# A change to a kernel

A Trainium2 kernel in raw Bass. Each change is traced through the code before it is run; then its result is given, and at the end why.

## The inputs

From the reference program:

~~~python
kernel_name = 'mk_gnn_ffn_d2_gnn_r16_1f936d'
~~~

The reference program's inputs, by name, type and shape:

~~~text
x: float32 [625, 512]
src: int32 [20000]
dst: int32 [20000]
L0_gnn_W_conv: float32 [512, 128]
L0_gnn_b_conv: float32 [128]
L0_gnn_W_lin: float32 [128, 512]
L0_gnn_b_lin: float32 [512]
L0_ffn_Wa: float32 [3, 160, 160]
L0_ffn_ba: float32 [3, 160]
L0_ffn_Ws: float32 [3, 160, 160]
L0_ffn_bs: float32 [3, 160]
L1_gnn_W: float32 [3, 512, 512]
L1_gnn_b: float32 [3, 512]
L1_ffn_Wr: float32 [15, 512]
L1_ffn_br: float32 [15]
L1_ffn_W1: float32 [16, 512, 2048]
L1_ffn_b1: float32 [16, 2048]
L1_ffn_W2: float32 [16, 2048, 512]
L1_ffn_b2: float32 [16, 512]
~~~

## The kernel

This version passes the check below. Parts that the changes do not touch are left out, as marked.

~~~python
from contextlib import ExitStack
import numpy as np
import concourse.bass as bass
from concourse import mybir
F32 = mybir.dt.float32
BF16 = mybir.dt.bfloat16
F16 = mybir.dt.float16
I32 = mybir.dt.int32
U32 = mybir.dt.uint32
ALU = mybir.AluOpType
ACT = mybir.ActivationFunctionType
AX = mybir.AxisListType
N_NODES, DIM, N_EDGES = 625, 512, 20000
NCH = 5
NC = N_NODES // NCH
KD = DIM // 128
HALF = (N_NODES + 1) // 2
NPAD = 2 * HALF
HALVES = ((0, HALF), (HALF, N_NODES))
EPS = 1e-5
ET = N_EDGES // NC
RUNS = 5
RUN_TILES = ET // RUNS
RING = 4
GROUPS = RUN_TILES // RING
PACK = 4096.0
HIGH_BIAS = RUN_TILES * NC / 2 / PACK
GE = 160
GH = GE // 2
NF = 5
RESULT = 100
NE, HID = 16, 2048
MH = HID // 128
SA, SB_ = 64, 32
SLOTS = SA + SB_
MORE = (N_NODES - 1) // SLOTS
MAX_PAIRS = NE // 2 + -(-MORE // 2)
TAB = 2 * MAX_PAIRS
ROUND = 12582912.0
def build(nc, x, src, dst, Wconv, bconv, Wlin, blin, Wa, ba, Ws, bs, Wg, bg, Wr, br, W1, b1, W2, b2, out):
    ctx = ExitStack()
    with ctx:
        ctx.enter_context(nc.allow_non_contiguous_dma(reason="small bias columns"))
        def sb(name, shape, dt=F32):
            return ctx.enter_context(nc.sbuf_tensor(name, shape, dt))
        def sem(name):
            return ctx.enter_context(nc.semaphore(name))
# ... lines 48 to 50 left out
        xn = sb("xn", [128, NCH, DIM])
        XT = sb("XT", [128, 4 * NPAD])
        H = sb("H", [128, NCH * DIM])
        FB = sb("FB", [128, 4 * NPAD])
        C = sb("C", [128, NCH, NPAD])
        G = sb("G", [128, KD * DIM])
        ident = sb("ident", [128, 128])
        ones = sb("ones", [128, 128])
        ones16 = sb("ones16", [128, 128], BF16)
        tri16 = sb("tri16", [128, 128], BF16)
        iota_i = FB[:, 0:NPAD].bitcast(I32)
        rev_i = FB[:, NPAD:NPAD + NCH * 64].bitcast(I32)
        iota = sb("iota", [128, NPAD], F16)
        rev = sb("rev", [128, NCH, 64], F16)
        stats = sb("stats", [128, NCH, 6])
# ... lines 66 to 72 left out
        wr_T = sb("wr_T", [128, KD, 15])
        dis_c = sb("dis_c", [128, NCH])
        w3_T = sb("w3_T", [128, 2, 2, 2])
        feat = sb("feat", [128, NCH, NF, 2])
        small = sb("small", [128, 728])
        gidx = sb("gidx", [128, NCH], U32)
        tab = sb("tab", [1, TAB], I32)
# ... lines 80 to 83 left out
        P = ctx.enter_context(nc.psum_tensor("P", [128, 8, 512], F32))
        S = H[:, 0:RING * HALF].bitcast(BF16).rearrange("p (r n) -> p r n", r=RING)
        D = H[:, 1252:1252 + RING * 157].bitcast(BF16).rearrange("p (r n) -> p r n", r=RING)
        v_sb = FB[:, 0:NCH * HALF].rearrange("p (m n) -> p m n", m=NCH)
        hi_sb = G[:, 0:3 * HALF].rearrange("p (m n) -> p m n", m=3)
        wconv = H[:, 1880:1880 + DIM].rearrange("p (k n) -> p k n", k=KD)
        h0 = FB[:, 1764:1764 + NCH * 128].rearrange("p (c n) -> p c n", c=NCH)
        ei = G[:, 0:2 * ET].bitcast(I32).rearrange("p (s t) -> p s t", s=2)
        blin_b = H[:, 640:640 + DIM]
        ef = small[:, 0:3 * ET].rearrange("p (s t) -> p s t", s=3)
        eg = small[:, 3 * ET:4 * ET]
        dis_r = FB[:, 0:NPAD]
        XTn = XT[:, :].rearrange("p (k n) -> p k n", k=KD)
        FBn = FB[:, :].rearrange("p (k n) -> p k n", k=KD)
        Hn = H[:, :].rearrange("p (c n) -> p c n", c=NCH)
# ... lines 99 to 101 left out
        wmid = sb("wmid", [128, 2, 2, GE])
# ... lines 103 to 107 left out
        def ffn_group(g):
            layer, q, s, m, h = g // 16, g // 8 % 2, g // 4 % 2, g // 2 % 2, g % 2
            a, b = HALVES[h]
            dst_ap = ffn_view((hid2 if layer else hid1)[q])[0:GH, m, s, a:b]
            return layer, q, m, s, dst_ap, a, b
        def ffn_view(t):
            return t[:, 0:4 * N_NODES].rearrange("p (m s n) -> p m s n", m=2, s=2)
# ... lines 115 to 125 left out
        x_dram = nc.dram_tensor("x_rows", [(TAB + 1) * SLOTS, DIM], F32, kind="Internal").ap()
        y_dram = nc.dram_tensor("y_rows", [TAB * SLOTS, DIM], F32, kind="Internal").ap()
        def sv(at, *dims):
            n = int(np.prod(dims))
            v = small[:, at:at + n]
            names = " ".join(f"d{i}" for i in range(len(dims)))
            if len(dims) > 1:
                v = v.rearrange(f"p ({names}) -> p {names}", **{f"d{i}": d for i, d in enumerate(dims)})
            return v
        leaf = sv(150, NCH, NE)
        oh16 = small[:, 230:230 + NCH * NE // 2].bitcast(BF16).rearrange("p (c e) -> p c e", e=NE)
        s_edges, s_x, s_wconv, s_blin, s_cols = (sem(n) for n in ("edges_in", "x_in", "wconv_in", "blin_in", "cols_in"))
# ... lines 138 to 141 left out
        s_iota, s_ident, s_rev, s_ones, s_c0, s_winz, s_xb = (sem(n) for n in
            ("iota_ready", "ident_ready", "rev_ready", "ones_ready", "counts_cleared", "win_cleared", "x_plus_blin"))
        s_pool = sem("pool_chain")
        s_zero, s_yz = sem("zeros_ready"), sem("zeros_stored")
        s_dve = sem("dve_chain")
        s_act = sem("act_chain")
        s_var, s_std, s_ln = sem("var_ready"), sem("std_ready"), sem("layernorm_ready")
        s_tp, s_tpc = sem("transposed"), sem("transposed_copied")
        s_h0, s_h0c = sem("h0_ready"), sem("h0_copied")
        s_onehot, s_used = sem("onehot_ready"), sem("onehot_used")
        s_cnt, s_cntc, s_high, s_acc = (sem(n) for n in ("count_bank_done", "count_bank_free", "count_high_ready", "count_added"))
        s_deg, s_sq, s_dis, s_disc, s_A = (sem(n) for n in ("degree_ready", "sqrt_degree_ready", "dis_ready", "dis_col", "adjacency_ready"))
        s_dcp = sem("dis_col_product")
        s_agg0, s_agg0c, s_lin, s_x1 = sem("agg0_ready"), sem("agg0_copied"), sem("lin_ready"), sem("x1_ready")
        s_feat, s_fT, s_fTc, s_wmid, s_wmidc = (sem(n) for n in ("feat_ready", "featT", "featT_copied", "wmid_T", "wmid_copied"))
        s_fm, s_fd, s_fa, s_y3 = sem("ffn_mm"), sem("ffn_dve_copied"), sem("ffn_act_copied"), sem("ffn_out_ready")
        s_xsum = sem("x1_plus_norm")
        s_gh, s_ghc, s_ga, s_gac, s_x3 = (sem(n) for n in ("gnn_h", "gnn_h_copied", "gnn_agg", "gnn_agg_copied", "x3_ready"))
        s_wrT, s_wrTc, s_lg, s_oh, s_rank, s_table = (sem(n) for n in ("wr_T", "wr_T_copied", "logits", "onehot16", "ranks", "table_ready"))
# ... lines 161 to 168 left out
        def rows16(n):
            return ((0, n // 16 * 16), (n // 16 * 16, n))
        n_zero = [0]
        @block.sync
        def _(sp):
            sp.dma_start(ei[0:NC, 1, :], dst.rearrange("(p t) -> p t", t=ET)).then_inc(s_edges, 16)
            sp.dma_start(ei[0:NC, 0, :], src.rearrange("(p t) -> p t", t=ET)).then_inc(s_edges, 16)
# ... lines 176 to 203 left out
            sp.wait_ge(s_used, ET)
            sp.dma_start(blin_b[0:NC, :], blin.rearrange("(a n) -> a n", a=1).to_broadcast([NC, DIM])).then_inc(s_blin, 16)
            sp.wait_ge(s_h0, 2)
            sp.dma_start(wlin, Wlin).then_inc(s_wlin, 16)
            sp.wait_ge(s_winz, 1)
# ... lines 209 to 224 left out
            def load_rows(b, i):
                sp.dma_start(xr[b], x_dram[bass.ds(i * SLOTS, SLOTS), :]).then_inc(s_xr[b], 16)
# ... lines 227 to 254 left out
        def _(pool):
            n = [0]
            def link(ins):
                n[0] += 1
                ins.then_inc(s_pool, 1)
                pool.wait_ge(s_pool, n[0])
# ... lines 261 to 269 left out
            nc.gpsimd.affine_select(out=tri16[:, :], in_=ones[:, :], compare_op=ALU.is_gt, fill=0.0, base=0,
                                    pattern=[[1, 128]], channel_multiplier=-1).then_inc(s_ones, 1)
            link(nc.gpsimd.memset(C[:, :, :], 0.0))
            nc.gpsimd.affine_select(out=C[0:NC, :, :], in_=C[0:NC, :, :], compare_op=ALU.not_equal, fill=1.0, base=0,
                                    pattern=[[NC, NCH], [-1, NPAD]], channel_multiplier=1).then_inc(s_c0, 1)
            pool.wait_ge(s_onehot, 1)
            nc.gpsimd.memset(G[:, 1024:1024 + 4 * GE], 0.0).then_inc(s_winz, 1)
            pool.wait_ge(s_c0, 1)
            pool.sem_inc(s_acc, 1)
            n0 = n[0]
            with pool.Fori(0, RUNS) as r:
                for m in range(NCH):
                    step = n0 + (r * NCH + m) * 2
                    v, hi = v_sb[0:NC, m, :], hi_sb[0:NC, m % 3, :]
                    pool.wait_ge(s_high, r * NCH + m + 1)
                    nc.gpsimd.tensor_tensor(C[0:NC, m, HALF:NPAD], C[0:NC, m, HALF:NPAD], hi, ALU.add)
                    nc.gpsimd.tensor_scalar(hi, hi, -PACK, None, ALU.mult).then_inc(s_pool, 1)
                    pool.wait_ge(s_pool, step + 1)
                    nc.gpsimd.tensor_tensor(v, v, hi, ALU.add).then_inc(s_pool, 1)
                    pool.wait_ge(s_pool, step + 2)
                    nc.gpsimd.tensor_tensor(C[0:NC, m, 0:HALF], C[0:NC, m, 0:HALF], v, ALU.add).then_inc(s_acc, 1)
            pool.wait_ge(s_blin, 16)
            pool.wait_ge(s_ln, 1)
            nc.gpsimd.tensor_tensor(xs[0:NC, :, :], xs[0:NC, :, :],
                                    blin_b[0:NC, :].unsqueeze(1).to_broadcast([NC, NCH, DIM]), ALU.add).then_inc(s_xb, 1)
# ... lines 295 to 316 left out
        def _(act):
            ln_no = [0]
            def sqrt_var():
                ln_no[0] += 1
                act.wait_ge(s_var, ln_no[0])
                nc.scalar.activation(rstd[0:NC, :], rstd[0:NC, :], ACT.Sqrt).then_inc(s_std, 1)
            tp_no = [0]
            def copy_transposed():
                for c in range(NCH):
                    tp_no[0] += 1
                    act.wait_ge(s_tp, tp_no[0])
                    nc.scalar.activation(XTn[:, :, c * NC:(c + 1) * NC], P[:, c, 0:KD * NC].rearrange("p (k n) -> p k n", k=KD),
                                         ACT.Copy).then_inc(s_tpc, 1)
            act.sem_inc(s_cntc, NCH)
            with act.Fori(0, RUNS) as r:
                act.wait_ge(s_acc, r * NCH + 1)
                for m in range(NCH):
                    if m < NCH - 1:
                        act.wait_ge(s_cnt, r * (NCH - 1) + m + 1)
                    else:
                        act.wait_ge(s_used, (r + 1) * RUN_TILES)
                    nc.scalar.activation(v_sb[0:NC, m, :], P[0:NC, m, 0:HALF], ACT.Copy).then_inc(s_cntc, 1)
                for m in range(NCH):
                    hi = hi_sb[0:NC, m % 3, :]
                    step = (r * NCH + m) * 2
                    act.wait_ge(s_cntc, r * NCH + NCH + m + 1)
                    if m >= 3:
                        act.wait_ge(s_acc, r * NCH + m - 1)
                    nc.scalar.activation(hi, v_sb[0:NC, m, :], ACT.Copy, bias=-HIGH_BIAS, scale=1.0 / PACK).then_inc(s_act, 1)
                    act.wait_ge(s_act, step + 1)
                    nc.scalar.activation(hi, hi, ACT.Copy, bias=ROUND).then_inc(s_act, 1)
                    act.wait_ge(s_act, step + 2)
                    nc.scalar.activation(hi, hi, ACT.Copy, bias=-ROUND).then_inc(s_high, 1)
            act.wait_ge(s_wmid, 1)
            for q in range(2):
                nc.scalar.activation(wmid[0:GH, q, :, :], P[0:GH, 6 + q, 128:128 + 2 * GE].rearrange("p (k o) -> p k o", k=2),
                                     ACT.Copy).then_inc(s_wmidc, 1)
            nc.scalar.activation(wr_T[:, :, :], P[:, 7, 0:KD * 15].rearrange("p (k o) -> p k o", k=KD), ACT.Copy).then_inc(s_wmidc, 1)
            sqrt_var()
            copy_transposed()
            act.wait_ge(s_h0, 1)
            nc.scalar.activation(h0[0:NC, 0:4, :], P[0:NC, 5, :].rearrange("p (c n) -> p c n", c=4), ACT.Copy).then_inc(s_h0c, 1)
            act.wait_ge(s_h0, 2)
            nc.scalar.activation(h0[0:NC, 4, :], P[0:NC, 6, 0:128], ACT.Copy).then_inc(s_h0c, 1)
            for i, (a, b) in enumerate(HALVES):
                act.wait_ge(s_deg, i + 1)
                nc.scalar.activation(dis_r[:, a:b], P[:, i, 0:b - a], ACT.Sqrt).then_inc(s_sq, 1)
# ... lines 364 to 415 left out
        def _(pe):
            def count_tile(r, tile, j, first=False, last=False):
                pe.wait_ge(s_onehot, tile + 1)
                for m in range(NCH):
                    if first:
                        pe.wait_ge(s_cntc, r * NCH + m + 1)
                    mm = nc.tensor.matmul(P[0:NC, m, 0:HALF], S[0:NC, j, m * NC:(m + 1) * NC], D[0:NC, j, 0:HALF],
                                          start=first, stop=last, skip_group_check=True)
                    if last and m < NCH - 1:
                        mm.then_inc(s_cnt, 1)
                mm.then_inc(s_used, 1)
            with pe.Fori(0, RUNS) as r:
                for j in range(RING):
                    count_tile(r, r * RUN_TILES + j, j, first=(j == 0))
                with pe.Fori(1, GROUPS - 1) as g:
                    for j in range(RING):
                        count_tile(r, r * RUN_TILES + g * RING + j, j)
                for j in range(RING):
                    count_tile(r, r * RUN_TILES + (GROUPS - 1) * RING + j, j, last=(j == RING - 1))
            pe.wait_ge(s_ident, 1)
            pe.wait_ge(s_ffnw, 16 * 11)
            for q in range(2):
# ... lines 438 to 441 left out
            for k in range(KD):
                t = nc.tensor.transpose(P[:, 7, k * 15:(k + 1) * 15], wr_nat[:, k * 128:(k + 1) * 128], ident[0:15, 0:15])
            t.then_inc(s_wmid, 1)
            ln_no = [0]
            def transpose_norm():
                ln_no[0] += 1
                pe.wait_ge(s_ln, ln_no[0])
                for c in range(NCH):
                    for k in range(KD):
                        t = nc.tensor.transpose(P[:, c, k * NC:(k + 1) * NC], xn[0:NC, c, k * 128:(k + 1) * 128], ident[0:NC, 0:NC])
                    t.then_inc(s_tp, 1)
            pe.wait_ge(s_cntc, NCH * (RUNS + 1))
            transpose_norm()
            pe.wait_ge(s_wmidc, 3)
            pe.wait_ge(s_wconv, 16)
            for c in range(NCH):
                pe.wait_ge(s_tpc, c + 1)
                for k in range(KD):
                    mm = nc.tensor.matmul(P[0:NC, 5 + c // 4, (c % 4) * 128:(c % 4 + 1) * 128], XTn[:, k, c * NC:(c + 1) * NC],
                                          wconv[:, k, :], start=(k == 0), stop=(k == KD - 1))
                if c >= 3:
                    mm.then_inc(s_h0, 1)
            pe.wait_ge(s_ones, 2)
            for c in range(NCH):
                pe.wait_ge(s_acc, NCH * (RUNS - 1) + c + 2)
                for i, (a, b) in enumerate(HALVES):
                    mm = nc.tensor.matmul(P[:, i, 0:b - a], ones[0:NC, :], C[0:NC, c, a:b], start=(c == 0), stop=(c == NCH - 1))
                    if c == NCH - 1:
                        mm.then_inc(s_deg, 1)
            pe.wait_ge(s_dis, 2)
            for c in range(NCH):
                mm = nc.tensor.matmul(P[0:NC, 7, 400 + c:401 + c], dis_r[0:1, c * NC:(c + 1) * NC], ones[0:1, 0:1], start=True, stop=True)
            mm.then_inc(s_dcp, 1)
            pe.wait_ge(s_h0c, 2)
            for c in range(NCH):
                pe.wait_ge(s_A, c + 1)
# ... lines 478 to 521 left out
            def gnn_h(l):
                pe.wait_ge(s_gw, 16 * (l + 1))
                for c in range(NCH):
                    for k in range(KD):
                        mm = nc.tensor.matmul(P[0:NC, c, :], XTn[:, k, c * NC:(c + 1) * NC], Gw[:, k, :], start=(k == 0), stop=(k == KD - 1))
                    mm.then_inc(s_gh, 1)
# ... lines 528 to 565 left out
            def transpose_rows(use, b):
                pe.wait_ge(s_xr[b], 16 * use)
                for k in range(KD):
                    t = nc.tensor.transpose(P[:, 6, k * SLOTS:(k + 1) * SLOTS], xr[b][:, k * 128:(k + 1) * 128], ident[0:SLOTS, 0:SLOTS])
                t.then_inc(s_xT, 1)
# ... lines 571 to 598 left out
                    def second_a(q):
                        pe.wait_ge(s_w2[b][q], 16 * (p + 1))
                        pe.wait_ge(s_gelu, 8 * i + q + 1)
                        for m in range(4 * q, 4 * q + 4):
                            for g in range(2):
                                nc.tensor.matmul(P[g * SA:(g + 1) * SA, 7, 0:256], hT[:, m, 0:SA], w2_sb[b][:, m, g * 256:(g + 1) * 256],
                                                 start=(m == 0), stop=(m == MH - 1))
                    def second_b(q):
                        pe.wait_ge(s_gelu, 8 * i + 4 + q + 1)
                        for m in range(4 * q, 4 * q + 4):
                            for g in range(4):
                                mm = nc.tensor.matmul(P[g * SB_:(g + 1) * SB_, 5, 0:128], hT[:, m, SA:SLOTS], w2_sb[b][:, m, g * 128:(g + 1) * 128],
                                                      start=(m == 0), stop=(m == MH - 1))
                        mm.then_inc(s_l2, 1)
# ... lines 613 to 625 left out
        def _(dve):
            n = [0]
            def link(ins):
                n[0] += 1
                ins.then_inc(s_dve, 1)
                dve.wait_ge(s_dve, n[0])
            tt, ts, stt = nc.vector.tensor_tensor, nc.vector.tensor_scalar, nc.vector.scalar_tensor_tensor
            dve.wait_ge(s_edges, 32)
            nc.vector.tensor_copy(ef[0:NC, 0, :], ei[0:NC, 0, :])
            link(nc.vector.tensor_copy(ef[0:NC, 1, :], ei[0:NC, 1, :]))
            link(ts(eg[0:NC, :], ef[0:NC, 1, :], float(HALF), None, ALU.is_ge))
            ts(ef[0:NC, 2, :], eg[0:NC, :], PACK - 1.0, 1.0, ALU.mult, ALU.add)
            link(stt(ef[0:NC, 1, :], eg[0:NC, :], -float(HALF), ef[0:NC, 1, :], ALU.mult, ALU.add))
            dve.wait_ge(s_iota, 2)
            nc.vector.tensor_copy(thr[:, :], thr_i[:, :])
            link(nc.vector.tensor_copy(iota[:, :], iota_i[:, :]))
            dve.wait_ge(s_rev, 1)
            nc.vector.tensor_copy(rev[:, :, :].rearrange("p c n -> p (c n)"), rev_i[:, 0:NCH * 64])
            def onehot(tile, j):
                nc.vector.tensor_scalar(S[0:NC, j, :], iota[0:NC, :], ef[0:NC, 0, bass.ds(tile, 1)], None, ALU.is_equal)
                ts(D[0:NC, j, 0:HALF + 1], iota[0:NC, 0:HALF + 1], ef[0:NC, 1, bass.ds(tile, 1)], ef[0:NC, 2, bass.ds(tile, 1)],
                   ALU.is_equal, ALU.mult).then_inc(s_onehot, 1)
            for j in range(RING):
                onehot(j, j)
            with dve.Fori(0, ET // RING - 1) as g:
                for j in range(RING):
                    dve.wait_ge(s_used, g * RING + j + 1)
                    onehot(g * RING + RING + j, j)
            ln_no = [0]
            def norm(chunk_ready=None):
                for c in range(NCH):
                    if chunk_ready:
                        chunk_ready(c)
                    last = nc.vector.bn_stats(stats[0:NC, c, :], xs[0:NC, c, :])
                link(last)
                for c in range(NCH):
                    last = nc.vector.bn_aggr(mv[0:NC, c, :], stats[0:NC, c, :])
                link(last)
                ts(rstd[0:NC, :], mv[0:NC, :, 1], EPS, None, ALU.add).then_inc(s_var, 1)
                ln_no[0] += 1
                dve.wait_ge(s_std, ln_no[0])
                link(nc.vector.reciprocal(rstd[0:NC, :], rstd[0:NC, :]))
                for c in range(NCH):
                    last = ts(xn[0:NC, c, :], xs[0:NC, c, :], mv[0:NC, c, 0:1], rstd[0:NC, c:c + 1], ALU.subtract, ALU.mult)
                last.then_inc(s_ln, 1)
            dve.wait_ge(s_x, 32)
            dve.wait_ge(s_yz, n_zero[0])
            norm()
            for i, (a, b) in enumerate(HALVES):
                dve.wait_ge(s_sq, i + 1)
                nc.vector.reciprocal(dis_r[:, a:b], dis_r[:, a:b]).then_inc(s_dis, 1)
            dve.wait_ge(s_dcp, 1)
            nc.vector.tensor_copy(dis_c[0:NC, :], P[0:NC, 7, 400:400 + NCH]).then_inc(s_disc, 1)
            dve.wait_ge(s_disc, 1)
            for c in range(NCH):
                stt(C[0:NC, c, 0:N_NODES], C[0:NC, c, 0:N_NODES], dis_c[0:NC, c:c + 1], dis_r[0:NC, 0:N_NODES],
                    ALU.mult, ALU.mult).then_inc(s_A, 1)
            dve.wait_ge(s_xb, 1)
            def x1_chunk(c):
                dve.wait_ge(s_lin, c + 1)
                tt(xs[0:NC, c, :], xs[0:NC, c, :], P[0:NC, c, :], ALU.add).then_inc(s_x1, 1)
                dve.wait_ge(s_x1, c + 1)
# ... lines 688 to 732 left out
            with dve.Fori(0, 3) as l:
                for c in range(NCH):
                    dve.wait_ge(s_gh, l * NCH + c + 1)
                    nc.vector.tensor_copy(Hn[0:NC, c, :], P[0:NC, c, :]).then_inc(s_ghc, 1)
            dve.wait_ge(s_bg2, 16)
            def x3_chunk(c):
                dve.wait_ge(s_ga, 4 * KD + c + 1)
                link(tt(xn[0:NC, c, :], P[0:NC, (5 + c) % 8, :], bg2_b[0:NC, :], ALU.add))
                stt(xs[0:NC, c, :], xn[0:NC, c, :], 0.0, xs[0:NC, c, :], ALU.max, ALU.add).then_inc(s_x3, 1)
                dve.wait_ge(s_x3, c + 1)
# ... lines 743 to 771 left out
            def picked(to, values):
                link(tt(pick[0:NC], leaf[0:NC], values, ALU.mult))
                link(nc.vector.tensor_reduce(to[0:NC, :], pick[0:NC], AX.X, ALU.add))
# ... lines 775 to 792 left out
            def copy_inputs(i, b):
                dve.wait_ge(s_xT, i + 1)
                nc.vector.tensor_copy(xT[b], P[:, 6, 0:KD * SLOTS].rearrange("p (k s) -> p k s", k=KD)).then_inc(s_xTc, 1)
# ... lines 796 to 814 left out
_INS = ["x", "src", "dst", "L0_gnn_W_conv", "L0_gnn_b_conv", "L0_gnn_W_lin", "L0_gnn_b_lin", "L0_ffn_Wa", "L0_ffn_ba",
        "L0_ffn_Ws", "L0_ffn_bs", "L1_gnn_W", "L1_gnn_b", "L1_ffn_Wr", "L1_ffn_br", "L1_ffn_W1", "L1_ffn_b1",
        "L1_ffn_W2", "L1_ffn_b2"]
def kernel(**inputs):
# ... lines 819 to 824 left out
    for name in _INS:
        a = _np.ascontiguousarray(inputs[name])
        arrays[f"in_{name}"] = a
        args.append(nc.dram_tensor(f"in_{name}", a.shape, _mybir.dt.from_np(a.dtype), kind="ExternalInput").ap())
    args.append(nc.dram_tensor("out_0", (N_NODES, DIM), _mybir.dt.float32, kind="ExternalOutput").ap())
# ... lines 830 to 833 left out
~~~

## The check

Each version is built for the chip and then run in the instruction-level simulator with its race detector on. The run must end, and the outputs must be finite and agree with the reference within bounds. A version can fail by a data race, a semaphore race, a deadlock, NaN or inf, wrong values, a read of memory that it has not written, or a refusal by the build. The simulator fills memory that was never written with NaN and refuses most reads of bytes that still belong to an earlier tile. The race detector takes semaphore waits and drains, with what follows from them, as order. Queue order serves between TensorE's matmuls and transposes, except in the row-tile case below; on another engine it does not order a compute instruction's write after an earlier compute instruction's read, whatever the distance. It also counts as data races, when nothing orders them, two engines on one PSUM bank and 32-partition quadrant, reads included; two matmuls from different row tiles of one tiling mode into one bank and quadrant; and two Pool instructions in which different Q7 cores both read or both write the same 16 partitions, the cores being counted from each operand's start partition. A wait on an engine's compute instruction covers its earlier compute instructions. Most reads of SBUF or PSUM bytes last written under another tensor's name are refused, padding included.

## Change 1, to the kernel above

~~~diff
--- before.py
+++ after.py
@@ -18,13 +18,10 @@
 NPAD = 2 * HALF
 HALVES = ((0, HALF), (HALF, N_NODES))
 EPS = 1e-5
-ET = N_EDGES // NC
-RUNS = 5
-RUN_TILES = ET // RUNS
 RING = 4
-GROUPS = RUN_TILES // RING
-PACK = 4096.0
-HIGH_BIAS = RUN_TILES * NC / 2 / PACK
+GROUP = RING * NC
+EG = N_EDGES // GROUP
+DW = NC + 1
 GE = 160
 GH = GE // 2
 NF = 5
@@ -58,8 +55,8 @@
         ones = sb("ones", [128, 128])
         ones16 = sb("ones16", [128, 128], BF16)
         tri16 = sb("tri16", [128, 128], BF16)
-        iota_i = FB[:, 0:NPAD].bitcast(I32)
-        rev_i = FB[:, NPAD:NPAD + NCH * 64].bitcast(I32)
+        iota_i = XT[:, 1792:1792 + NPAD].bitcast(I32)
+        rev_i = H[:, 1504:1504 + NCH * 64].bitcast(I32)
         iota = sb("iota", [128, NPAD], F16)
         rev = sb("rev", [128, NCH, 64], F16)
         stats = sb("stats", [128, NCH, 6])
@@ -76,22 +73,25 @@
         feat = sb("feat", [128, NCH, NF, 2])
         small = sb("small", [128, 728])
         gidx = sb("gidx", [128, NCH], U32)
+        ranges = sb("ranges", [1, 3, NCH], I32)
         tab = sb("tab", [1, TAB], I32)
         npairs_t = sb("npairs_t", [1, 1], I32)
         thr_i = sb("thr_i", [128, 16], I32)
         thr = sb("thr", [128, 16])
         lidx = sb("lidx", [128, NCH], U32)
         P = ctx.enter_context(nc.psum_tensor("P", [128, 8, 512], F32))
+        assert RING * HALF + RING * DW // 2 <= 1504
         S = H[:, 0:RING * HALF].bitcast(BF16).rearrange("p (r n) -> p r n", r=RING)
-        D = H[:, 1252:1252 + RING * 157].bitcast(BF16).rearrange("p (r n) -> p r n", r=RING)
-        v_sb = FB[:, 0:NCH * HALF].rearrange("p (m n) -> p m n", m=NCH)
-        hi_sb = G[:, 0:3 * HALF].rearrange("p (m n) -> p m n", m=3)
+        D = H[:, RING * HALF:RING * HALF + RING * DW // 2].bitcast(BF16).rearrange("p (r n) -> p r n", r=RING)
+        loops = G[:, 0:NCH * NC].bitcast(BF16)
+        ident16 = loops[0:NC, GROUP:GROUP + NC]
         wconv = H[:, 1880:1880 + DIM].rearrange("p (k n) -> p k n", k=KD)
         h0 = FB[:, 1764:1764 + NCH * 128].rearrange("p (c n) -> p c n", c=NCH)
-        ei = G[:, 0:2 * ET].bitcast(I32).rearrange("p (s t) -> p s t", s=2)
+        ei = FB[0:EG, 0:2 * GROUP].bitcast(I32).rearrange("p (s e) -> p s e", s=2)
+        er = FB[0:EG, 2 * GROUP:4 * GROUP].rearrange("p (s e) -> p s e", s=2)
+        ew = 2 * EG - 1
+        ef = small[:, 0:2 * RING * ew].rearrange("p (s j g) -> p s j g", s=2, j=RING)
         blin_b = H[:, 640:640 + DIM]
-        ef = small[:, 0:3 * ET].rearrange("p (s t) -> p s t", s=3)
-        eg = small[:, 3 * ET:4 * ET]
         dis_r = FB[:, 0:NPAD]
         XTn = XT[:, :].rearrange("p (k n) -> p k n", k=KD)
         FBn = FB[:, :].rearrange("p (k n) -> p k n", k=KD)
@@ -139,18 +139,18 @@
         s_w1 = [sem(f"w1_in{b}") for b in range(2)]
         s_w2 = [[sem(f"w2_in{b}_{q}") for q in range(4)] for b in range(2)]
         s_xr = [sem(f"tile_rows_in{b}") for b in range(2)]
-        s_iota, s_ident, s_rev, s_ones, s_c0, s_winz, s_xb = (sem(n) for n in
-            ("iota_ready", "ident_ready", "rev_ready", "ones_ready", "counts_cleared", "win_cleared", "x_plus_blin"))
+        s_iota, s_ident, s_rev, s_ones, s_loops, s_winz, s_xb = (sem(n) for n in
+            ("iota_ready", "ident_ready", "rev_ready", "ones_ready", "loops_ready", "win_cleared", "x_plus_blin"))
         s_pool = sem("pool_chain")
         s_zero, s_yz = sem("zeros_ready"), sem("zeros_stored")
         s_dve = sem("dve_chain")
-        s_act = sem("act_chain")
         s_var, s_std, s_ln = sem("var_ready"), sem("std_ready"), sem("layernorm_ready")
         s_tp, s_tpc = sem("transposed"), sem("transposed_copied")
         s_h0, s_h0c = sem("h0_ready"), sem("h0_copied")
         s_onehot, s_used = sem("onehot_ready"), sem("onehot_used")
-        s_cnt, s_cntc, s_high, s_acc = (sem(n) for n in ("count_bank_done", "count_bank_free", "count_high_ready", "count_added"))
-        s_deg, s_sq, s_dis, s_disc, s_A = (sem(n) for n in ("degree_ready", "sqrt_degree_ready", "dis_ready", "dis_col", "adjacency_ready"))
+        s_er, s_mm, s_ecol, s_mmrow, s_range = (sem(n) for n in ("edge_floats", "group_min_max", "edge_columns", "min_max_rows", "ranges_ready"))
+        s_blk, s_h0s = sem("block_counted"), sem("h0_scaled")
+        s_sq, s_dis, s_disc, s_A = (sem(n) for n in ("sqrt_degree_ready", "dis_ready", "dis_col", "adjacency_ready"))
         s_dcp = sem("dis_col_product")
         s_agg0, s_agg0c, s_lin, s_x1 = sem("agg0_ready"), sem("agg0_copied"), sem("lin_ready"), sem("x1_ready")
         s_feat, s_fT, s_fTc, s_wmid, s_wmidc = (sem(n) for n in ("feat_ready", "featT", "featT_copied", "wmid_T", "wmid_copied"))
@@ -171,8 +171,8 @@
         n_zero = [0]
         @block.sync
         def _(sp):
-            sp.dma_start(ei[0:NC, 1, :], dst.rearrange("(p t) -> p t", t=ET)).then_inc(s_edges, 16)
-            sp.dma_start(ei[0:NC, 0, :], src.rearrange("(p t) -> p t", t=ET)).then_inc(s_edges, 16)
+            for i, e in enumerate((src, dst)):
+                sp.dma_start(ei[:, i, :], e.rearrange("(g e) -> g e", e=GROUP)).then_inc(s_edges, 16)
             xv = x.rearrange("(c p) d -> p c d", p=NC)
             for a, b in rows16(NC):
                 sp.dma_start(xs[a:b, :, :], xv[a:b]).then_inc(s_x, 16)
@@ -201,7 +201,7 @@
                 for q in range(4):
                     sp.dma_start(w2_sb[b][:, 4 * q:4 * q + 4, :],
                                  W2[b, q * DIM:(q + 1) * DIM, :].rearrange("(m p) n -> p m n", p=128)).then_inc(s_w2[b][q], 16)
-            sp.wait_ge(s_used, ET)
+            sp.wait_ge(s_blk, NCH)
             sp.dma_start(blin_b[0:NC, :], blin.rearrange("(a n) -> a n", a=1).to_broadcast([NC, DIM])).then_inc(s_blin, 16)
             sp.wait_ge(s_h0, 2)
             sp.dma_start(wlin, Wlin).then_inc(s_wlin, 16)
@@ -269,25 +269,10 @@
             link(nc.gpsimd.memset(ones[:, :], 1.0))
             nc.gpsimd.affine_select(out=tri16[:, :], in_=ones[:, :], compare_op=ALU.is_gt, fill=0.0, base=0,
                                     pattern=[[1, 128]], channel_multiplier=-1).then_inc(s_ones, 1)
-            link(nc.gpsimd.memset(C[:, :, :], 0.0))
-            nc.gpsimd.affine_select(out=C[0:NC, :, :], in_=C[0:NC, :, :], compare_op=ALU.not_equal, fill=1.0, base=0,
-                                    pattern=[[NC, NCH], [-1, NPAD]], channel_multiplier=1).then_inc(s_c0, 1)
-            pool.wait_ge(s_onehot, 1)
+            link(nc.gpsimd.memset(loops[:, :], 0.0))
+            nc.gpsimd.affine_select(out=ident16, in_=ident16, compare_op=ALU.not_equal, fill=1.0, base=0,
+                                    pattern=[[-1, NC]], channel_multiplier=1).then_inc(s_loops, 1)
             nc.gpsimd.memset(G[:, 1024:1024 + 4 * GE], 0.0).then_inc(s_winz, 1)
-            pool.wait_ge(s_c0, 1)
-            pool.sem_inc(s_acc, 1)
-            n0 = n[0]
-            with pool.Fori(0, RUNS) as r:
-                for m in range(NCH):
-                    step = n0 + (r * NCH + m) * 2
-                    v, hi = v_sb[0:NC, m, :], hi_sb[0:NC, m % 3, :]
-                    pool.wait_ge(s_high, r * NCH + m + 1)
-                    nc.gpsimd.tensor_tensor(C[0:NC, m, HALF:NPAD], C[0:NC, m, HALF:NPAD], hi, ALU.add)
-                    nc.gpsimd.tensor_scalar(hi, hi, -PACK, None, ALU.mult).then_inc(s_pool, 1)
-                    pool.wait_ge(s_pool, step + 1)
-                    nc.gpsimd.tensor_tensor(v, v, hi, ALU.add).then_inc(s_pool, 1)
-                    pool.wait_ge(s_pool, step + 2)
-                    nc.gpsimd.tensor_tensor(C[0:NC, m, 0:HALF], C[0:NC, m, 0:HALF], v, ALU.add).then_inc(s_acc, 1)
             pool.wait_ge(s_blin, 16)
             pool.wait_ge(s_ln, 1)
             nc.gpsimd.tensor_tensor(xs[0:NC, :, :], xs[0:NC, :, :],
@@ -321,46 +306,31 @@
                 act.wait_ge(s_var, ln_no[0])
                 nc.scalar.activation(rstd[0:NC, :], rstd[0:NC, :], ACT.Sqrt).then_inc(s_std, 1)
             tp_no = [0]
+            def copy_chunk(c, bank):
+                tp_no[0] += 1
+                act.wait_ge(s_tp, tp_no[0])
+                nc.scalar.activation(XTn[:, :, c * NC:(c + 1) * NC], P[:, bank, 0:KD * NC].rearrange("p (k n) -> p k n", k=KD),
+                                     ACT.Copy).then_inc(s_tpc, 1)
             def copy_transposed():
                 for c in range(NCH):
-                    tp_no[0] += 1
-                    act.wait_ge(s_tp, tp_no[0])
-                    nc.scalar.activation(XTn[:, :, c * NC:(c + 1) * NC], P[:, c, 0:KD * NC].rearrange("p (k n) -> p k n", k=KD),
-                                         ACT.Copy).then_inc(s_tpc, 1)
-            act.sem_inc(s_cntc, NCH)
-            with act.Fori(0, RUNS) as r:
-                act.wait_ge(s_acc, r * NCH + 1)
-                for m in range(NCH):
-                    if m < NCH - 1:
-                        act.wait_ge(s_cnt, r * (NCH - 1) + m + 1)
-                    else:
-                        act.wait_ge(s_used, (r + 1) * RUN_TILES)
-                    nc.scalar.activation(v_sb[0:NC, m, :], P[0:NC, m, 0:HALF], ACT.Copy).then_inc(s_cntc, 1)
-                for m in range(NCH):
-                    hi = hi_sb[0:NC, m % 3, :]
-                    step = (r * NCH + m) * 2
-                    act.wait_ge(s_cntc, r * NCH + NCH + m + 1)
-                    if m >= 3:
-                        act.wait_ge(s_acc, r * NCH + m - 1)
-                    nc.scalar.activation(hi, v_sb[0:NC, m, :], ACT.Copy, bias=-HIGH_BIAS, scale=1.0 / PACK).then_inc(s_act, 1)
-                    act.wait_ge(s_act, step + 1)
-                    nc.scalar.activation(hi, hi, ACT.Copy, bias=ROUND).then_inc(s_act, 1)
-                    act.wait_ge(s_act, step + 2)
-                    nc.scalar.activation(hi, hi, ACT.Copy, bias=-ROUND).then_inc(s_high, 1)
-            act.wait_ge(s_wmid, 1)
-            for q in range(2):
-                nc.scalar.activation(wmid[0:GH, q, :, :], P[0:GH, 6 + q, 128:128 + 2 * GE].rearrange("p (k o) -> p k o", k=2),
-                                     ACT.Copy).then_inc(s_wmidc, 1)
-            nc.scalar.activation(wr_T[:, :, :], P[:, 7, 0:KD * 15].rearrange("p (k o) -> p k o", k=KD), ACT.Copy).then_inc(s_wmidc, 1)
+                    copy_chunk(c, c)
             sqrt_var()
-            copy_transposed()
+            for t in range(NCH):
+                act.wait_ge(s_blk, t + 1)
+                nc.scalar.activation(dis_r[0:NC, t * NC:(t + 1) * NC], P[0:NC, 2 * (t % 3) + 1, NC:2 * NC], ACT.Sqrt).then_inc(s_sq, 1)
+                if t == 0:
+                    act.wait_ge(s_wmid, 1)
+                    for q in range(2):
+                        nc.scalar.activation(wmid[0:GH, q, :, :], P[0:GH, 6 + q, 128:128 + 2 * GE].rearrange("p (k o) -> p k o", k=2),
+                                             ACT.Copy).then_inc(s_wmidc, 1)
+                    nc.scalar.activation(wr_T[:, :, :], P[:, 7, 0:KD * 15].rearrange("p (k o) -> p k o", k=KD), ACT.Copy).then_inc(s_wmidc, 1)
+                else:
+                    copy_chunk(t - 1, 6)
+            copy_chunk(4, 0)
             act.wait_ge(s_h0, 1)
-            nc.scalar.activation(h0[0:NC, 0:4, :], P[0:NC, 5, :].rearrange("p (c n) -> p c n", c=4), ACT.Copy).then_inc(s_h0c, 1)
+            nc.scalar.activation(h0[0:NC, 0:4, :], P[0:NC, 7, :].rearrange("p (c n) -> p c n", c=4), ACT.Copy).then_inc(s_h0c, 1)
             act.wait_ge(s_h0, 2)
-            nc.scalar.activation(h0[0:NC, 4, :], P[0:NC, 6, 0:128], ACT.Copy).then_inc(s_h0c, 1)
-            for i, (a, b) in enumerate(HALVES):
-                act.wait_ge(s_deg, i + 1)
-                nc.scalar.activation(dis_r[:, a:b], P[:, i, 0:b - a], ACT.Sqrt).then_inc(s_sq, 1)
+            nc.scalar.activation(h0[0:NC, 4, :], P[0:NC, 1, 0:128], ACT.Copy).then_inc(s_h0c, 1)
             act.wait_ge(s_cols, 16 * 4)
             for i, (a, b) in enumerate(HALVES):
                 act.wait_ge(s_agg0, i + 1)
@@ -414,26 +384,57 @@
                         act.dma_start(y_dram[bass.ds(i * SLOTS + SA, SB_), g * 128:(g + 1) * 128], y_sb[b][g * SB_:(g + 1) * SB_, 256:384]).then_inc(s_yst[b], 16)
         @block.tensor
         def _(pe):
-            def count_tile(r, tile, j, first=False, last=False):
-                pe.wait_ge(s_onehot, tile + 1)
-                for m in range(NCH):
-                    if first:
-                        pe.wait_ge(s_cntc, r * NCH + m + 1)
-                    mm = nc.tensor.matmul(P[0:NC, m, 0:HALF], S[0:NC, j, m * NC:(m + 1) * NC], D[0:NC, j, 0:HALF],
-                                          start=first, stop=last, skip_group_check=True)
-                    if last and m < NCH - 1:
-                        mm.then_inc(s_cnt, 1)
-                mm.then_inc(s_used, 1)
-            with pe.Fori(0, RUNS) as r:
+            pe.wait_ge(s_ident, 1)
+            pe.wait_ge(s_er, 1)
+            for i in range(2):
                 for j in range(RING):
-                    count_tile(r, r * RUN_TILES + j, j, first=(j == 0))
-                with pe.Fori(1, GROUPS - 1) as g:
+                    at = (i * RING + j) * EG
+                    t = nc.tensor.transpose(P[0:NC, 6, at:at + EG], er[:, i, j * NC:(j + 1) * NC], ident[0:EG, 0:EG])
+            t.then_inc(s_ecol, 1)
+            pe.wait_ge(s_mm, 1)
+            for i in range(2):
+                mm = nc.tensor.matmul(P[0:1, 7, i * EG:(i + 1) * EG], stats[0:EG, 0, i:i + 1], ident[0:EG, 0:EG], start=True, stop=True)
+            mm.then_inc(s_mmrow, 1)
+            pe.wait_ge(s_ones, 2)
+            pe.wait_ge(s_loops, 1)
+            pe.wait_ge(s_range, 1)
+            def count_block(t):
+                b0 = 2 * (t % 3)
+                odd = t % 2
+                if t >= 3:
+                    pe.wait_ge(s_A, t - 2)
+                length = pe.value_load(ranges[0:1, 1, t:t + 1], min_val=1, max_val=EG)
+                base = pe.value_load(ranges[0:1, 2, t:t + 1], min_val=0, max_val=NCH * EG)
+                nc.tensor.matmul(P[0:NC, b0, 0:4 * NC], ident16, loops[0:NC, 0:4 * NC], start=True, stop=False, skip_group_check=True)
+                nc.tensor.matmul(P[0:NC, b0 + 1, 0:2 * NC], ident16, loops[0:NC, 0:2 * NC], start=True, stop=False, skip_group_check=True)
+                with pe.Fori(0, length) as u:
                     for j in range(RING):
-                        count_tile(r, r * RUN_TILES + g * RING + j, j)
-                for j in range(RING):
-                    count_tile(r, r * RUN_TILES + (GROUPS - 1) * RING + j, j, last=(j == RING - 1))
-            pe.wait_ge(s_ident, 1)
+                        pe.wait_ge(s_onehot, (base + u) * RING + j + 1)
+                        hot = D[0:NC, j, odd:odd + NC]
+                        for m in range(NCH):
+                            nc.tensor.matmul(P[0:NC, b0 + m // 4, (m % 4) * NC:(m % 4 + 1) * NC], S[0:NC, j, m * NC:(m + 1) * NC], hot,
+                                             start=False, stop=False, skip_group_check=True)
+                        nc.tensor.matmul(P[0:NC, b0 + 1, NC:2 * NC], ones16[0:NC, 0:NC], hot,
+                                         start=False, stop=False, skip_group_check=True).then_inc(s_used, 1)
+                nc.tensor.matmul(P[0:NC, b0 + 1, NC:2 * NC], ones16[0:NC, 0:NC], ident16, start=False, stop=False, skip_group_check=True)
+                w = GROUP - t * NC
+                nc.tensor.matmul(P[0:NC, b0, 0:4 * NC], ident16, loops[0:NC, w:w + 4 * NC], start=False, stop=True, skip_group_check=True)
+                nc.tensor.matmul(P[0:NC, b0 + 1, 0:2 * NC], ident16, loops[0:NC, w + 4 * NC:w + 6 * NC],
+                                 start=False, stop=True, skip_group_check=True).then_inc(s_blk, 1)
+            def transpose_chunk(c, bank):
+                for k in range(KD):
+                    t = nc.tensor.transpose(P[:, bank, k * NC:(k + 1) * NC], xn[0:NC, c, k * 128:(k + 1) * 128], ident[0:NC, 0:NC])
+                t.then_inc(s_tp, 1)
+            def conv_chunk(c, bank, at):
+                pe.wait_ge(s_tpc, c + 1)
+                for k in range(KD):
+                    mm = nc.tensor.matmul(P[0:NC, bank, at:at + 128], XTn[:, k, c * NC:(c + 1) * NC],
+                                          wconv[:, k, :], start=(k == 0), stop=(k == KD - 1))
+                if c >= 3:
+                    mm.then_inc(s_h0, 1)
+            count_block(0)
             pe.wait_ge(s_ffnw, 16 * 11)
+            pe.wait_ge(s_range, 1)
             for q in range(2):
                 for k in range(2):
                     for m in range(2):
@@ -442,39 +443,32 @@
             for k in range(KD):
                 t = nc.tensor.transpose(P[:, 7, k * 15:(k + 1) * 15], wr_nat[:, k * 128:(k + 1) * 128], ident[0:15, 0:15])
             t.then_inc(s_wmid, 1)
-            ln_no = [0]
+            count_block(1)
+            pe.wait_ge(s_wmidc, 3)
+            pe.wait_ge(s_ln, 1)
+            pe.wait_ge(s_wconv, 16)
+            transpose_chunk(0, 6)
+            for t in range(2, NCH):
+                count_block(t)
+                conv_chunk(t - 2, 7, (t - 2) * 128)
+                transpose_chunk(t - 1, 6)
+            pe.wait_ge(s_A, 4)
+            transpose_chunk(4, 0)
+            conv_chunk(3, 7, 3 * 128)
+            conv_chunk(4, 1, 0)
+            ln_no = [1]
             def transpose_norm():
                 ln_no[0] += 1
                 pe.wait_ge(s_ln, ln_no[0])
                 for c in range(NCH):
-                    for k in range(KD):
-                        t = nc.tensor.transpose(P[:, c, k * NC:(k + 1) * NC], xn[0:NC, c, k * 128:(k + 1) * 128], ident[0:NC, 0:NC])
-                    t.then_inc(s_tp, 1)
-            pe.wait_ge(s_cntc, NCH * (RUNS + 1))
-            transpose_norm()
-            pe.wait_ge(s_wmidc, 3)
-            pe.wait_ge(s_wconv, 16)
-            for c in range(NCH):
-                pe.wait_ge(s_tpc, c + 1)
-                for k in range(KD):
-                    mm = nc.tensor.matmul(P[0:NC, 5 + c // 4, (c % 4) * 128:(c % 4 + 1) * 128], XTn[:, k, c * NC:(c + 1) * NC],
-                                          wconv[:, k, :], start=(k == 0), stop=(k == KD - 1))
-                if c >= 3:
-                    mm.then_inc(s_h0, 1)
-            pe.wait_ge(s_ones, 2)
-            for c in range(NCH):
-                pe.wait_ge(s_acc, NCH * (RUNS - 1) + c + 2)
-                for i, (a, b) in enumerate(HALVES):
-                    mm = nc.tensor.matmul(P[:, i, 0:b - a], ones[0:NC, :], C[0:NC, c, a:b], start=(c == 0), stop=(c == NCH - 1))
-                    if c == NCH - 1:
-                        mm.then_inc(s_deg, 1)
-            pe.wait_ge(s_dis, 2)
-            for c in range(NCH):
-                mm = nc.tensor.matmul(P[0:NC, 7, 400 + c:401 + c], dis_r[0:1, c * NC:(c + 1) * NC], ones[0:1, 0:1], start=True, stop=True)
+                    transpose_chunk(c, c)
+            pe.wait_ge(s_dis, NCH)
+            for c in range(NCH):
+                mm = nc.tensor.matmul(P[0:NC, 5, 400 + c:401 + c], dis_r[0:1, c * NC:(c + 1) * NC], ones[0:1, 0:1], start=True, stop=True)
             mm.then_inc(s_dcp, 1)
-            pe.wait_ge(s_h0c, 2)
-            for c in range(NCH):
-                pe.wait_ge(s_A, c + 1)
+            pe.wait_ge(s_h0s, 1)
+            pe.wait_ge(s_A, NCH)
+            for c in range(NCH):
                 for i, (a, b) in enumerate(HALVES):
                     mm = nc.tensor.matmul(P[:, 2 + i, 0:b - a], h0[0:NC, c, :], C[0:NC, c, a:b], start=(c == 0), stop=(c == NCH - 1))
                     if c == NCH - 1:
@@ -631,26 +625,64 @@
                 dve.wait_ge(s_dve, n[0])
             tt, ts, stt = nc.vector.tensor_tensor, nc.vector.tensor_scalar, nc.vector.scalar_tensor_tensor
             dve.wait_ge(s_edges, 32)
-            nc.vector.tensor_copy(ef[0:NC, 0, :], ei[0:NC, 0, :])
-            link(nc.vector.tensor_copy(ef[0:NC, 1, :], ei[0:NC, 1, :]))
-            link(ts(eg[0:NC, :], ef[0:NC, 1, :], float(HALF), None, ALU.is_ge))
-            ts(ef[0:NC, 2, :], eg[0:NC, :], PACK - 1.0, 1.0, ALU.mult, ALU.add)
-            link(stt(ef[0:NC, 1, :], eg[0:NC, :], -float(HALF), ef[0:NC, 1, :], ALU.mult, ALU.add))
+            link(nc.vector.tensor_copy(er, ei))
+            dve.sem_inc(s_er, 1)
+            nc.vector.tensor_reduce(stats[0:EG, 0, 0:1], er[:, 1, :], AX.X, ALU.min)
+            nc.vector.tensor_reduce(stats[0:EG, 0, 1:2], er[:, 1, :], AX.X, ALU.max).then_inc(s_mm, 1)
             dve.wait_ge(s_iota, 2)
             nc.vector.tensor_copy(thr[:, :], thr_i[:, :])
             link(nc.vector.tensor_copy(iota[:, :], iota_i[:, :]))
             dve.wait_ge(s_rev, 1)
             nc.vector.tensor_copy(rev[:, :, :].rearrange("p c n -> p (c n)"), rev_i[:, 0:NCH * 64])
-            def onehot(tile, j):
-                nc.vector.tensor_scalar(S[0:NC, j, :], iota[0:NC, :], ef[0:NC, 0, bass.ds(tile, 1)], None, ALU.is_equal)
-                ts(D[0:NC, j, 0:HALF + 1], iota[0:NC, 0:HALF + 1], ef[0:NC, 1, bass.ds(tile, 1)], ef[0:NC, 2, bass.ds(tile, 1)],
-                   ALU.is_equal, ALU.mult).then_inc(s_onehot, 1)
-            for j in range(RING):
-                onehot(j, j)
-            with dve.Fori(0, ET // RING - 1) as g:
-                for j in range(RING):
-                    dve.wait_ge(s_used, g * RING + j + 1)
-                    onehot(g * RING + RING + j, j)
+            up, down = FB[0:1, 2400:2400 + EG], FB[0:1, 2440:2440 + EG]
+            dif, occ = (FB[0:1, 2000 + i * NCH * EG:2000 + (i + 1) * NCH * EG].rearrange("p (t g) -> p t g", g=EG) for i in range(2))
+            lo, hi, cnt, cum5 = (small[0:1, 640 + 5 * i:645 + 5 * i] for i in range(4))
+            first = iota[0:1, 0:NCH * NC].rearrange("p (t n) -> p t n", n=NC)[:, :, 0:1].to_broadcast([1, NCH, EG])
+            ts(up, iota[0:1, 0:EG], 1.0, None, ALU.add)
+            ts(down, iota[0:1, 0:EG], -1.0, float(EG), ALU.mult, ALU.add)
+            dve.wait_ge(s_ecol, 1)
+            nc.vector.tensor_copy(ef[0:NC, :, :, 0:EG], P[0:NC, 6, 0:2 * RING * EG].rearrange("p (s j g) -> p s j g", s=2, j=RING))
+            dve.wait_ge(s_mmrow, 1)
+            link(tt(dif, P[0:1, 7, EG:2 * EG].unsqueeze(1).to_broadcast([1, NCH, EG]), first, ALU.subtract))
+            link(ts(occ, dif, 0.0, None, ALU.is_ge))
+            link(tt(dif, P[0:1, 7, 0:EG].unsqueeze(1).to_broadcast([1, NCH, EG]), first, ALU.subtract))
+            link(stt(occ, dif, float(NC), occ, ALU.is_lt, ALU.mult))
+            link(tt(dif, occ, down.unsqueeze(1).to_broadcast([1, NCH, EG]), ALU.mult))
+            link(tt(occ, occ, up.unsqueeze(1).to_broadcast([1, NCH, EG]), ALU.mult))
+            nc.vector.tensor_reduce(lo, dif, AX.X, ALU.max)
+            link(nc.vector.tensor_reduce(hi, occ, AX.X, ALU.max))
+            link(ts(lo, lo, -1.0, float(EG), ALU.mult, ALU.add))
+            link(ts(lo, lo, float(EG - 1), None, ALU.min))
+            link(tt(cnt, hi, lo, ALU.subtract))
+            link(ts(cnt, cnt, 1.0, None, ALU.max))
+            dve.wait_ge(s_ones, 2)
+            link(nc.vector.tensor_tensor_scan(cum5, ones[0:1, 0:NCH], cnt, 0.0, ALU.mult, ALU.add))
+            nc.vector.tensor_copy(ranges[0:1, 0, :], lo)
+            nc.vector.tensor_copy(ranges[0:1, 1, :], cnt)
+            tt(ranges[0:1, 2, :], cum5, cnt, ALU.subtract).then_inc(s_range, 1)
+            dve.wait_ge(s_range, 1)
+            dve.sem_inc(s_used, RING)
+            def onehots(t):
+                lo_g = dve.value_load(ranges[0:1, 0, t:t + 1], min_val=0, max_val=EG - 1)
+                length = dve.value_load(ranges[0:1, 1, t:t + 1], min_val=1, max_val=EG)
+                base = dve.value_load(ranges[0:1, 2, t:t + 1], min_val=0, max_val=NCH * EG)
+                even = t * NC - t % 2
+                with dve.Fori(0, length) as u:
+                    for j in range(RING):
+                        dve.wait_ge(s_used, (base + u) * RING + j + 1)
+                        ts(S[0:NC, j, :], iota[0:NC, :], ef[0:NC, 0, j, bass.ds(lo_g + u, 1)], None, ALU.is_equal)
+                        ts(D[0:NC, j, :], iota[0:NC, even:even + DW], ef[0:NC, 1, j, bass.ds(lo_g + u, 1)], None,
+                           ALU.is_equal).then_inc(s_onehot, 1)
+            def scale_block(t):
+                cols = slice(t * NC, (t + 1) * NC)
+                row = dis_r[0:NC, cols]
+                dve.wait_ge(s_sq, t + 1)
+                nc.vector.reciprocal(row, row).then_inc(s_dis, 1)
+                dve.wait_ge(s_dis, t + 1)
+                b0 = 2 * (t % 3)
+                tt(C[0:NC, 0:4, cols], P[0:NC, b0, 0:4 * NC].rearrange("p (m n) -> p m n", m=4),
+                   row.unsqueeze(1).to_broadcast([NC, 4, NC]), ALU.mult)
+                tt(C[0:NC, 4, cols], P[0:NC, b0 + 1, 0:NC], row, ALU.mult).then_inc(s_A, 1)
             ln_no = [0]
             def norm(chunk_ready=None):
                 for c in range(NCH):
@@ -668,18 +700,19 @@
                 for c in range(NCH):
                     last = ts(xn[0:NC, c, :], xs[0:NC, c, :], mv[0:NC, c, 0:1], rstd[0:NC, c:c + 1], ALU.subtract, ALU.mult)
                 last.then_inc(s_ln, 1)
+            onehots(0)
             dve.wait_ge(s_x, 32)
             dve.wait_ge(s_yz, n_zero[0])
             norm()
-            for i, (a, b) in enumerate(HALVES):
-                dve.wait_ge(s_sq, i + 1)
-                nc.vector.reciprocal(dis_r[:, a:b], dis_r[:, a:b]).then_inc(s_dis, 1)
+            for t in range(1, NCH):
+                onehots(t)
+                scale_block(t - 1)
+            scale_block(NCH - 1)
             dve.wait_ge(s_dcp, 1)
-            nc.vector.tensor_copy(dis_c[0:NC, :], P[0:NC, 7, 400:400 + NCH]).then_inc(s_disc, 1)
+            nc.vector.tensor_copy(dis_c[0:NC, :], P[0:NC, 5, 400:400 + NCH]).then_inc(s_disc, 1)
             dve.wait_ge(s_disc, 1)
-            for c in range(NCH):
-                stt(C[0:NC, c, 0:N_NODES], C[0:NC, c, 0:N_NODES], dis_c[0:NC, c:c + 1], dis_r[0:NC, 0:N_NODES],
-                    ALU.mult, ALU.mult).then_inc(s_A, 1)
+            dve.wait_ge(s_h0c, 2)
+            tt(h0[0:NC], h0[0:NC], dis_c[0:NC, :].unsqueeze(2).to_broadcast([NC, NCH, 128]), ALU.mult).then_inc(s_h0s, 1)
             dve.wait_ge(s_xb, 1)
             def x1_chunk(c):
                 dve.wait_ge(s_lin, c + 1)
@@ -733,7 +766,7 @@
             with dve.Fori(0, 3) as l:
                 for c in range(NCH):
                     dve.wait_ge(s_gh, l * NCH + c + 1)
-                    nc.vector.tensor_copy(Hn[0:NC, c, :], P[0:NC, c, :]).then_inc(s_ghc, 1)
+                    ts(Hn[0:NC, c, :], P[0:NC, c, :], dis_c[0:NC, c:c + 1], None, ALU.mult).then_inc(s_ghc, 1)
             dve.wait_ge(s_bg2, 16)
             def x3_chunk(c):
                 dve.wait_ge(s_ga, 4 * KD + c + 1)
~~~

### Trace

1. Hunks in order.
 - Constants: GROUP = 4*125 = 500, EG = 40, DW = 126; ET, RUNS, PACK removed.
 - iota_i moves to XT[1792:2418] (NPAD = 626), rev_i to H[1504:1824].
 - New `ranges`; S = H[0:1252], D = H[1252:1504]; `loops` = G[0:625] as 1250 bf16; ident16 = loops columns 500..624; ei = FB[0:40, 0:1000], er = FB[0:40, 1000:2000]; ef = small[0:632], with ew = 79.
 - Semaphores: s_c0, s_act, s_cnt, s_cntc, s_high, s_acc, s_deg go; s_loops, s_er, s_mm, s_ecol, s_mmrow, s_range, s_blk, s_h0s come.
 - SP: edge loads by group; blin_b waits s_blk >= 5.
 - Pool: C memset and the accumulate loop go; loops/ident16 are written; the G[1024:1664] memset loses its s_onehot wait.
 - ACT: sqrt per block, copies interleaved on banks 6, 0, 7, 1.
 - PE: edge transposes into bank 6, min/max rows in bank 7, count_block on bank pairs (0,1),(2,3),(4,5), conv in 7 and 1, dis columns in 5.
 - DVE: ranges, onehots, scale_block, h0 scaling, and gnn_h copies scaled by dis_c.

2. Edge load. `e.rearrange("(g e) -> g e", e=GROUP)` gives [40, 500] for 20000 edges. `link(nc.vector.tensor_copy(er, ei))` follows s_edges >= 32. ei is a bitcast of FB rows 0..39, and er is FB as F32, so the copy is int to float. FB spans 4*626 = 2504 words; `down` ends at 2480 and occ at 2400. Dif takes 2000..2199, occ 2200..2399, up 2400..2439. All fit, none overlapping er.

3. `dve.sem_inc(s_er, 1)` follows link's wait on s_dve, so the increment comes after completion. The reductions write stats[0:40, 0, 0:2]; s_mm rides on the second, and a wait on an engine's compute instruction covers its earlier compute instructions. PE then reads stats[0:EG,0,i:i+1] as K = 40, M = 1, out [1,40] in bank 7. norm() later overwrites stats; it follows s_mmrow, so it is ordered.

4. Transposes: in er[0:40, i, 125 columns], identity ident[0:40,0:40], out P[0:125, 6, at:at+40], 8*40 = 320 columns. fp32 throughout. The copy `ef[0:NC, :, :, 0:EG]` from P reads 320 columns. Ef stride is 79 per j, total 2*4*79 = 632 words, ending before lo at 640. The last scalar cnt/cum5 ends at 660 of 728. Why 79: lo_g + u can reach lo up to 39 plus 39 symbolically, so 0..78 is in bounds.

5. Is the ef copy ordered before the PE value-read path? onehots read ef on DVE after subsequent linked ops (s_dve waits), covering it. ef columns 40..78 are unwritten; reached only if lo + u >= 40. cnt = max(hi - lo, 1), with hi <= 40 and lo <= 39. With hi - lo >= 1, lo + u <= 39. In the empty case lo = 39, since dif max 0 gives lo = 40, then min 39; hi = 0; cnt = 1. Column 39 is read. Good.

6. Range logic. occ is 1 where max >= first and min - first < 125. down = 40 - g, max gives 40 - lo, so lo = 40 - (40 - lo). up = g + 1, max gives hi exclusive. Correct whatever the order of dst. `first` is iota[0, 0:625] with stride 125, F16 mixed with fp32 inputs; integers up to 625 are exact. `up` and `down` are written without a link; dif's and occ's products read them after later links, which cover them. `first` reads iota, which was linked.

7. P[0:1,7,...] as one PSUM input and iota SBUF as the other: one PSUM operand, legal. `.to_broadcast` of a [1,1,40] to [1,5,40] is the same idiom as elsewhere. PE against DVE in bank 7: PE's next bank 7 writes (wr transposes after count_block(0)) come after `pe.wait_ge(s_range, 1)`, which covers the DVE reads. Bank 6 likewise. Closed.

8. Bank 6 while the mmrow matmuls run in bank 7: different banks. But DVE reads bank 6 after s_ecol; PE writes bank 7 meanwhile. Fine.

9. tensor_tensor_scan computes state = ones*state + cnt, cumulative; s_ones >= 2 covers ones. `tt(ranges[0:1,2,:], cum5, cnt, subtract)` writes I32 from floats, exact. value_load on PE and DVE waits s_range. cum5 is linked before use.

10. Iota placement. iota_i in XT[1792:2418]: XT is 2504 words. Pool iota writes XT; the DVE conversion follows s_iota. The first other write to these columns of XT is ACT copy_chunk(0), ordered by s_tp after s_ln, itself after the DVE copy. rev_i in H[1504:1824]: S/D end at 1504; wconv is H[1880:2392], disjoint. blin_b is H[640:1152], over S, so it must follow the last PE read of S: s_blk >= 5 is on PE's last block matmul, after all counts. DVE's writes of S are consumed before that. Closed.

11. zeros: left-out lines may use XT, H or C for y_dram zero storage (`n_zero`, s_zero, s_yz); their source is not printed. No judgement.

12. G region. loops occupies words 0..624; G[1024:1664] is memset to 0 by Pool, then weights arrive in omitted lines after s_winz. ei formerly lay in G[0:320]; the old s_onehot wait guarded hi_sb or ei, neither in G now. loops is read by PE until s_blk 5. G's later user (weights at 1024+, window matmuls) is partly left out; what writes G[0:625] later is not visible. G weights for the GNN (Gw) load later under unseen waits.

13. loops memset is `memset(loops[:, :], 0.0)` on 128 partitions, linked; affine_select over ident16 with pattern [[-1,125]], base 0, multiplier 1: value p - n, not equal keeps, equal fills 1.0. Pool cores: same partitions per core. PE waits s_loops.

14. count_block columns. loops[0:125, 0:500] zeros: start=True zeroes b0 columns 0..499 with bits set. b0+1 columns 0..249 zero with bits set. Next, per edge tile, m = 0..3 to b0, m = 4 to b0+1 columns 0..124, degree to 125..249 using ones16, giving every row the column sum. Each accumulates. ident16 with ones16 adds 1 to degrees (self loop). Final: w = 500 - 125t; loops[w + c] is 1 at w + c = 500 + p, so c = 125t + p: block m = t, column p, diagonal. For t = 4: w = 0, b0 part loops[0:500] zero, b0+1 part loops[500:750] identity at 0..124. loops[625..749] zero. For t = 0: loops[500:1000], then [1000:1250]; end 1250 fits. For t = 3: w = 125, diagonal at 375. Right.

15. hot = D[0:125, j, odd:odd+125]; even = 125t - t%2, so D column odd corresponds to 125t. iota slice even:even+126; t = 4: 500..626, within 626. t = 1: 124..250. Start alignment keeps fp16 at 4 bytes. S is [0:NC, j, 626], matching iota 626; m*125 odd offset bf16 is 2-byte aligned. Good.

16. s_used / s_onehot. DVE incs s_used by RING = 4 at the start. Tile k = 4*(base+u)+j waits s_used >= k+1, meaning PE count >= k - 3, that is k-4 done, slot j free. But this sem_inc is DVE's and the PE increments are another's: can the wait be met by different increments? PE's first s_used needs s_onehot >= 1, which needs DVE past its sem_inc, so ordered. The earlier kernel also used such a preset for s_cntc on ACT, with PE waits. s_onehot waited by PE at k+1, cumulative. SP no longer waits s_used in printed lines.

17. Does s_onehot cover the S write? S ts precedes D ts on DVE; a wait on a compute instruction covers earlier compute ones. WAR across PE is through s_used, on the last matmul of the tile. Closed.

18. PE block t >= 3 waits s_A >= t - 2: t = 3 waits 1 (scale_block(0) read banks 0,1). ACT's sqrt read of bank 1 precedes via s_sq. t = 4 waits s_A >= 2. DVE order: onehots(0), norm, onehots(1), scale 0, onehots(2), scale 1, ... PE count_block(2) needs onehots(2), which comes after scale_block(0), needing s_sq 1 from ACT, which follows sqrt_var and s_blk 1. No cycle there.

19. ACT sequence: sqrt_var; t=0 sqrt; wait s_wmid (PE after count_block(0), s_ffnw); t=1: s_blk 2, then copy_chunk(0,6) waiting s_tp 1 (PE after block 1, s_wmidc 3, s_ln, s_wconv). t=2: s_blk 3, copy_chunk(1,6): transpose_chunk(1,6) follows conv_chunk(0) which waits s_tpc 1. So bank 6 reuse is ordered. t=4: s_blk 5, copy_chunk(3). Then PE waits s_A 4 (scale_block(3), after onehots(4), s_sq 4). transpose_chunk(4,0), conv 3, conv 4 waits s_tpc 5. No cycle. s_wconv's DMA is in left-out SP lines; H[1880] has no other printed user then.

20. Bank 0 at transpose_chunk(4,0): last block on bank 0 was t = 3, read by scale_block(3), s_A 4. Bank 1: sqrt for t = 3 precedes. Bank 1 conv 4 fine. Block 4 uses banks 2,3. Dis matmuls use bank 5: block 2, read by scale 2, covered.

21. Bank 7 conv over wr transposes: s_wmidc 3 first. conv chunks 0..3 each start=True in the same bank with disjoint columns; each is a complete group before the next. ACT reads bank 7 after s_h0 1, which chunk 3 sets; PE then goes on to bank 1. Bank 6 likewise. s_h0 2 follows chunk 4.

22. dis_r = FB[0:626], written from block 0 by ACT at rows 0..124. It overlays ei (FB[0:1000]), last read before. h0 = FB[1764:2404] overlays er, dif, occ and the first columns of up; ACT's h0 writes come after s_h0, after s_er reads and range work. down is 2440+, free. ACT write versus DVE's range reads: chain via s_range. Later uses of FB lie downstream.

23. Does anything read dis_r rows 125..127 or column 625? The matmul uses dis_r[0:1]. C columns 625 (HALVES end at 625) unread. HALVES (313, 625) are within written C[0:125, :, 0:625]. Padded C was zeroed earlier; the agg matmuls shown read a:b only.

24. GNN math: C now holds A*dis_dst. h0 multiplied by dis_c per source node, and gnn_h copies scaled by dis_c; the l-loop's Hn feeds C in the left-out aggregation. The FFN path does not use C as far as printed. h0's `link` to s_h0s; PE waits s_h0s and s_A 5. In the loop `tt(h0, h0, dis_c...)` in-place is fine.

25. scale_block writes C without s_A of earlier; C first use may be as zero source in unseen lines, whose s_yz wait precedes norm. The s_sq/s_dis pairing: ACT writes row, DVE reciprocates, PE waits s_dis 5. In-place reciprocal then wait, good. Is s_yz ordering intact given n_zero?

26. transpose_norm's old `s_cntc` wait is gone; ln_no starts at 1, so the next call waits beyond s_ln 1. tp_no continues 5. Matches conv: s_tpc 5.

27. `pool.wait_ge(s_ln,1)` for xs remains; norm's first reads of xs are covered. small: leaf/oh16 at 150+ reused later on DVE or elsewhere, after ef. Other engines' early writers to small are unseen.

28. Register pressure: value_load with Fori; PE loads 2 per block (10), DVE 3 per block (15), plus loop registers. The limit is not stated; a refusal is possible but unsupported. `(base + u) * RING + j + 1` is the existing expression kind, with two registers.

29. Weighing: the riskiest new access is reuse of bank pair 0/1 by block 3 while scaling and sqrt finish; `pe.wait_ge(s_A, t - 2)` closes it. Residual risk sits in left-out users of G, XT and H. The forecast is a pass.

Verdict before the run: it passes the check (chance of passing: 69 in 100).

### Result

The version passed the check.

## Why change 1 passed

A near version failed with a data race:

~~~text
RaceCondition: Single-core race (core 0)
READ(ones) without proper synchronization with prior op WRITE(ones) which is Pool instruction #13, but this READ is only synchronized with Pool instructions through #11.
Prior Instruction I-335 :  PL Memset out=[dt.float32@ones_set:[[128, 128], [1, 128]]] mode=Const constant=1065353216  update:S[pool_chain]++1
[cut]
~~~

From that version to this one:

~~~diff
--- before.py
+++ after.py
@@ -656,4 +656,5 @@
             link(tt(cnt, hi, lo, ALU.subtract))
             link(ts(cnt, cnt, 1.0, None, ALU.max))
+            dve.wait_ge(s_ones, 2)
             link(nc.vector.tensor_tensor_scan(cum5, ones[0:1, 0:NCH], cnt, 0.0, ALU.mult, ALU.add))
             nc.vector.tensor_copy(ranges[0:1, 0, :], lo)
~~~

The new read that the near version left unordered is `nc.vector.tensor_tensor_scan(cum5, ones[0:1, 0:NCH], cnt, 0.0, ALU.mult, ALU.add)`. `ones` is written on Pool by `link(nc.gpsimd.memset(ones[:, :], 1.0))`. The engines are unsynchronized, so DVE needs a semaphore wait that reaches that memset. `dve.wait_ge(s_ones, 2)` supplies it: the tri16 `affine_select`, issued after the memset's own `link` wait, carries one s_ones increment, and the other stands in left-out lines.

The near version differs only by lacking this wait. Its message names READ(ones) against Pool instruction #13, a Memset of `ones_set` that updates `pool_chain`, and says the read was synchronized only through #11. Likely #11 is the furthest that DVE's earlier waits reach: `s_iota`, `s_rev` and, through PE's `s_ident` wait, `s_ecol`. PE's own `pe.wait_ge(s_ones, 2)` comes after its `s_ecol` and `s_mmrow` increments, so DVE's waits on those carry no knowledge of `ones`. The deciding rule is from the message and the language's need for cross-engine waits.

The bank reuse also holds: `pe.wait_ge(s_A, t - 2)` makes block 3 wait for scale_block(0), whose own `s_sq` wait follows ACT's read of bank 1.

On a chip. No chip run of this version is shown, and a pass in the simulator leaves that open.

The trace in hindsight. Step 9 decided it: "s_ones >= 2 covers ones" is the very wait the near version lacks.

False steps:
- Step 23: "Padded C was zeroed earlier". The change removes `memset(C[:, :, :], 0.0)`, and no printed line writes column 625. Its other reason, reads limited to a:b, stands.
- Step 24: "h0's `link` to s_h0s" is a plain `.then_inc(s_h0s, 1)`, and that `tt` stands outside any loop.
- Step 12: "the old s_onehot wait guarded hi_sb or ei". The memset right after that wait writes G[1024:1664], clear of ei (G[0:320]) and hi_sb (G[0:939]); what the wait guarded is not shown.
- Step 7: the wr transposes are likely not PE's next bank 7 writes. ACT reads wmid from bank `6 + q`, so the q = 1 output, made in left-out lines before them, also lies in bank 7. It too follows `pe.wait_ge(s_range, 1)`, so the conclusion stands.

Steps 11, 12, 25 and 27 rested partly on left-out lines. Step 28's register doubt was a guess; the build accepted the kernel. The pass also settles, for the simulator, the doubts over unseen users of G, XT and H.

To carry over. When a change gives an engine a new read of a constant that Pool writes, check that this engine itself waits, directly or through a chain, on a semaphore reaching that write; another engine's later wait on it does not serve.
